# A change to a kernel

A Trainium2 kernel in raw Bass. Each change is traced through the code before it is run; then its result is given, and at the end why.

## The inputs

From the reference program:

~~~python
kernel_name = 'mk_xattn_ffn_d2_seqx_r4_1cfae7'
~~~

The reference program's inputs, by name, type and shape:

~~~text
x: float32 [4, 512, 512]
ctx_1024: float32 [4, 512, 256]
L0_xattn_Wq: float32 [128, 256]
L0_xattn_bq: float32 [128]
L0_xattn_Wk: float32 [128, 256]
L0_xattn_bk: float32 [128]
L0_ffn_w_router: float32 [512]
L0_ffn_wq: float32 [512, 2048]
L0_ffn_bq: float32 [2048]
L0_ffn_wk: float32 [512, 1024]
L0_ffn_bk: float32 [1024]
L0_ffn_wv: float32 [512, 1024]
L0_ffn_bv: float32 [1024]
L0_ffn_wo: float32 [2048, 512]
L0_ffn_w_gate: float32 [512, 2048]
L0_ffn_w_up: float32 [512, 2048]
L0_ffn_w_down: float32 [2048, 512]
L0_ffn_ln1_w: float32 [512]
L0_ffn_ln2_w: float32 [512]
L1_xattn_Wq: float32 [512, 512]
L1_xattn_bq: float32 [512]
L1_xattn_Wk: float32 [256, 512]
L1_xattn_bk: float32 [512]
L1_xattn_Wv: float32 [256, 512]
L1_xattn_bv: float32 [512]
L1_xattn_Wkv_dca: float32 [256, 1024]
L1_xattn_bkv_dca: float32 [1024]
L1_xattn_qn_w: float32 [32]
L1_xattn_qn_b: float32 [32]
L1_xattn_kn_w: float32 [32]
L1_xattn_kn_b: float32 [32]
L1_xattn_kn_dca_w: float32 [32]
L1_xattn_kn_dca_b: float32 [32]
L1_xattn_Wo: float32 [512, 512]
L1_xattn_bo: float32 [512]
L1_ffn_gate_w: float32 [512, 32]
L1_ffn_w_gate: float32 [32, 512, 352]
L1_ffn_w_up: float32 [32, 512, 352]
L1_ffn_w_down: float32 [32, 352, 512]
L1_ffn_sw_gate: float32 [512, 704]
L1_ffn_sw_up: float32 [512, 704]
L1_ffn_sw_down: float32 [704, 512]
~~~

## The kernel

This version passes the check below. Parts that the changes do not touch are left out, as marked.

~~~python
from contextlib import ExitStack
import numpy as np
import concourse.bass as bass
from concourse import mybir
F32 = mybir.dt.float32
F32R = mybir.dt.float32r
I32 = mybir.dt.int32
U32 = mybir.dt.uint32
ALU = mybir.AluOpType
ACT = mybir.ActivationFunctionType
AX = mybir.AxisListType
P = 128
# ... lines 13 to 23 left out
def sems(nc, c, prefix, names):
    made = [nc.alloc_semaphore(prefix + n) for n in names.split()]
    c.of_stage += made
    return made
# ... lines 28 to 43 left out
def load_constants(nc, c):
    with ExitStack() as stack:
        ctx_rows = sbuf(nc, stack, "ctx_rows", [P, 2, JT, CTX])
        const_loaded, ctx_even, ctx_odd, turned, copied = sems(
# ... lines 48 to 77 left out
def map_attention(nc, c):
    with ExitStack() as stack:
# ... lines 80 to 93 left out
        w_loaded, w_turned, w_copied = sems(nc, c, "a_", "w_loaded w_turned w_copied")
        x_loaded = sems(nc, c, "a_", " ".join(f"x_loaded{b}" for b in range(B)))
        var_ready, rstd_ready, xln_ready, xln_turned, xlnT_ready = sems(
            nc, c, "a_", "var_ready rstd_ready xln_ready xln_turned xlnT_ready")
        qk_ready, qkT_ready, energy_ready, max_ready, exp_ready, prob_ready = sems(
            nc, c, "a_", "qk_ready qkT_ready energy_ready max_ready exp_ready prob_ready")
        prob_turned, attT_ready, mixed, added, dve_chain = sems(
# ... lines 101 to 274 left out
def token_choice_ffn(nc, c):
# ... lines 276 to 284 left out
    with ExitStack() as kept:
# ... lines 286 to 294 left out
        heads_loaded, = sems(nc, c, "b_", "heads_loaded")
        with ExitStack() as stack:
# ... lines 297 to 315 left out
            router_loaded, loaded, var_ready, rstd_ready, score_ready, score_turned, score_T_ready, score_stored, scores_spread = sems(
                nc, c, "b_", "router_loaded loaded var_ready rstd_ready score_ready score_turned score_T_ready score_stored scores_spread")
            chosen_ready, slot_counted, hot_ready, gathered, hot_turned, chain_dve, gate_ready, gate_exp = sems(
                nc, c, "b_", "chosen_ready slot_counted hot_ready gathered hot_turned chain_dve gate_ready gate_exp")
# ... lines 320 to 340 left out
            def _(dve):
# ... lines 342 to 345 left out
                with dve.Fori(0, B) as b:
                    tiles = [bass.ds(b * JT + j, 1) for j in range(JT)]
# ... lines 348 to 360 left out
                with dve.Fori(0, B) as b:
                    for j in range(JT):
                        t = bass.ds(b * JT + j, 1)
# ... lines 364 to 368 left out
                with dve.Fori(0, B) as b:
                    dve.wait_ge(chain_dve, b + first)
                    of_batch = scores_of_batch[:, bass.ds(b, 1), :]
                    for j in range(JT):
                        t = bass.ds(b * JT + j, 1)
# ... lines 374 to 395 left out
                dve.wait_ge(gathered, 1)
# ... lines 397 to 423 left out
            def _(pe):
# ... lines 425 to 443 left out
                last.then_inc(gathered, 1)
# ... lines 445 to 447 left out
        def rms_turned(stack, pre, row, sq, which):
            ms = sbuf(nc, stack, pre + "ms", [P, GROUPS])
            squared, ms_ready, r_ready, row_ready, turned, hT_ready, chained = sems(
# ... lines 451 to 477 left out
        with ExitStack() as stack:
# ... lines 479 to 491 left out
            wo_even, wo_odd, bias_loaded, projected, biased_ready, qk_ready, qk_turned, qkT_ready = sems(
                nc, c, "b_", "wo_even wo_odd bias_loaded projected biased_ready qk_ready qk_turned qkT_ready")
            scored, max_ready, exp_ready, prob_ready, prob_turned, probT_ready, valued, oT_ready, out_ready, added = sems(
                nc, c, "b_", "scored max_ready exp_ready prob_ready prob_turned probT_ready valued oT_ready out_ready added")
            wo_loaded = [wo_even, wo_odd]
            turn_ready, masked, inverted = sems(nc, c, "b_", "turn_ready masked inverted")
# ... lines 498 to 516 left out
            def _(dve):
                rms_dve(dve)
                dve.wait_ge(bias_loaded, 4 * 16)
                def rotate(h, par):
                    dve.wait_ge(projected, h + 1)
                    for g in range(GROUPS):
                        last = nc.vector.tensor_tensor(qkv[:, par, g, :].unsqueeze(1), c.bank[g][:].unsqueeze(1),
                                                       bias[:, bass.ds(h, 1), :], ALU.add)
# ... lines 525 to 589 left out
            def _(pe):
                rms_pe(pe)
                pe.wait_ge(heads_loaded, 3 * CC * 16)
                def project(h, first=False):
                    if not first:
                        pe.wait_ge(biased_ready, h)
                    for g in range(GROUPS):
                        for k in range(CC):
                            last = nc.tensor.matmul(c.bank[g][:], hT[:, k, g * P:(g + 1) * P], w_heads[:, k, bass.ds(h, 1), :],
# ... lines 599 to 651 left out
        with ExitStack() as stack:
# ... lines 653 to 659 left out
            part_loaded = sems(nc, c, "b_", " ".join(f"part{n}_loaded" for n in range(PARTS)))
            gated, upped, silu_ready, mid_ready, mid_turned, midT_ready, out_ready = sems(
                nc, c, "b_", "gated upped silu_ready mid_ready mid_turned midT_ready mlp_ready")
            chain_dve, diff_ready, spread, landed = sems(nc, c, "b_", "chain3 diff_ready spread landed")
# ... lines 664 to 677 left out
            def _(dve):
# ... lines 679 to 694 left out
                for t in range(NT):
                    dve.wait_ge(spread, t + 1)
                    nc.vector.tensor_tensor(c.X[:, t, :], c.X[:, t, :], c.bank[t % 8][:], ALU.add).then_inc(landed, 1)
                    if t > 0:
                        row_stats(nc, dve, c, t - 1, landed, t)
                row_stats(nc, dve, c, NT - 1, landed, NT)
# ... lines 701 to 713 left out
            def _(pe):
# ... lines 715 to 747 left out
                for t in range(NT):
                    if t >= 8:
                        pe.wait_ge(landed, t - 7)
# ... lines 751 to 755 left out
def project_heads(nc, c):
# ... lines 757 to 759 left out
    with ExitStack() as stack:
# ... lines 761 to 781 left out
        q_loaded, loaded, kv_loaded, affine_loaded, var_ready, rstd_ready, rows_ready, rows_turned, rowsT_ready, ctx_ready = sems(
            nc, c, "x_", "q_loaded loaded kv_loaded affine_loaded var_ready rstd_ready rows_ready rows_turned rowsT_ready ctx_ready")
        q_weights_ready, kv_weights_ready, q_done, kv_done, q_copied, k_copied, hvar_ready, hrstd_ready, squared, dve_chain = sems(
            nc, c, "x_", "q_weights_ready kv_weights_ready q_done kv_done q_copied k_copied hvar_ready hrstd_ready squared dve_chain")
        q_scaled, k_scaled, zeroed, stored_even, stored_odd = sems(
# ... lines 787 to 963 left out
def context_attention(nc, c):
# ... lines 965 to 972 left out
    with ExitStack() as stack:
# ... lines 974 to 992 left out
        const_loaded, w_loaded, zeros_set, zeros_stored, sel_ready, blank_set = sems(
            nc, c, "y_", "const_loaded w_loaded zeros_set zeros_stored sel_ready blank_set")
        rows_even, rows_odd, v_even, v_odd = sems(nc, c, "y_", "rows_even rows_odd v_even v_odd")
        q_turned, k_turned, q_high, k_high, q_exact, k_exact, q_low, k_low = sems(
            nc, c, "y_", "q_turned k_turned q_high k_high q_exact k_exact q_low k_low")
        scored, max_ready, nmax_turned, nmaxT_ready, shifted, exp_ready, added_two, added_three = sems(
            nc, c, "y_", "scored max_ready nmax_turned nmaxT_ready shifted exp_ready added_two added_three")
        summed, sums_ready, inverted, scales_ready, main_valued, last_valued, main_scaled, last_scaled = sems(
            nc, c, "y_", "summed sums_ready inverted scales_ready main_valued last_valued main_scaled last_scaled")
        mixed, out_ready, added = sems(nc, c, "y_", "mixed out_ready added")
# ... lines 1003 to 1007 left out
        def _(sp):
# ... lines 1009 to 1021 left out
            LEAST = TOK * TOPK // P // JT
# ... lines 1023 to 1173 left out
        def _(pe):
# ... lines 1175 to 1262 left out
            for g in range(GROUPS + 6):
# ... lines 1264 to 1306 left out
                if GPB + 1 <= g < GROUPS + GPB + 1:
                    if g + 2 < GROUPS:
                        pe.wait_ge(exact_ready[1], g + 3)
                    elif here:
# ... lines 1311 to 1317 left out
TOPK = 6
# ... lines 1319 to 1321 left out
ROUTED_TILES = TOK * TOPK // P + E_
ROUTED_END = NT + ROUTED_TILES
TILES = ROUTED_END + NT
def route_tokens(nc, c, hs, slots, weights, tile_set, tiles_through):
    with ExitStack() as stack:
# ... lines 1327 to 1344 left out
        hot = sbuf(nc, stack, "r_hot", [P, TOPK, NT, E_])
# ... lines 1346 to 1349 left out
        slotsf = sbuf(nc, stack, "r_slotsf", [P, NT, TOPK])
# ... lines 1351 to 1358 left out
        loaded, var_ready, rstd_ready, rows_ready, rows_turned, rowsT_ready, gated, taken = sems(
            nc, c, "r_", "loaded var_ready rstd_ready rows_ready rows_turned rowsT_ready gated taken")
        exped, members_ready, counted, expert_ready, expert_turned, dve_chain, hs_stored, exp_ready, ones_set, hs_ready = sems(
# ... lines 1362 to 1377 left out
        def _(dve):
# ... lines 1379 to 1381 left out
            with dve.Fori(0, B) as b:
                for j in range(JT):
                    t = bass.ds(b * JT + j, 1)
# ... lines 1385 to 1387 left out
                for j in range(JT):
                    t = bass.ds(b * JT + j, 1)
# ... lines 1390 to 1393 left out
                nc.vector.tensor_scalar(score[:, bass.ds(b * JT, JT), :], c.bank[4][:, 0:JT * E_].rearrange("p (j e) -> p j e", j=JT),
# ... lines 1395 to 1420 left out
            link(nc.vector.reduce_sum(wsum[:], top[:, :, 0:TOPK], AX.X))
            link(nc.vector.reciprocal(wsum[:], wsum[:]))
            nc.vector.tensor_tensor(weights[:], top[:, :, 0:TOPK], wsum[:].unsqueeze(2).broadcast_to((P, NT, TOPK)), ALU.mult)
            wide = (P, NT, E_)
            for k in range(TOPK):
# ... lines 1426 to 1429 left out
            for k in range(2, TOPK):
                link(nc.vector.tensor_tensor(member[:], member[:], hot[:, k], ALU.add))
            link(nc.vector.memset(members_before[:, 0, :], 0.0))
            for t in range(1, NT):
                link(nc.vector.tensor_tensor(members_before[:, t, :], members_before[:, t - 1, :], member[:, t - 1, :], ALU.add))
            nc.vector.tensor_tensor(small[:], members_before[:, NT - 1, :], member[:, NT - 1, :], ALU.add).then_inc(members_ready, 1)
            dve.wait_ge(counted, 1)
            nc.vector.tensor_copy(place[:].rearrange("p t e -> p (t e)"), c.bank[5])
            link(nc.vector.tensor_copy(count[:], c.bank[6][:, 0:E_]))
            link(nc.vector.tensor_tensor(over[:], count[:].unsqueeze(2).broadcast_to((P, E_, NT)),
                                         steps[:].unsqueeze(1).broadcast_to((P, E_, NT)), ALU.is_gt))
            link(nc.vector.reduce_sum(tiles[:], over[:], AX.X))
            link(nc.vector.tensor_scalar(tiles[:], tiles[:], 1.0, None, ALU.max))
            link(nc.vector.tensor_tensor_scan(through[:], ones[:, 0:E_], tiles[:], 0.0, ALU.mult, ALU.add))
            link(nc.vector.tensor_tensor(first_slot[:], through[:], tiles[:], ALU.subtract))
            link(nc.vector.tensor_scalar(first_slot[:], first_slot[:], float(P), None, ALU.mult))
            link(nc.vector.tensor_scalar(small[:], through[:], part[:, 0:1], None, ALU.is_le, ALU.add, accum_out=expert_of[:]))
            nc.vector.tensor_scalar(expert_of[:], expert_of[:], float(E_ - 1), 1.0, ALU.min, ALU.add).then_inc(expert_ready, 1)
            link(nc.vector.tensor_tensor(place[:], place[:], first_slot[:].unsqueeze(1).broadcast_to(wide), ALU.add))
            for k in range(TOPK):
                link(nc.vector.tensor_tensor(work[:], hot[:, k], place[:], ALU.mult))
                link(nc.vector.reduce_sum(slotsf[:, :, k], work[:], AX.X))
            nc.vector.tensor_copy(slots[:], slotsf[:])
            nc.vector.tensor_scalar(tiles_through[:, 1:1 + E_], through[0:1, :], float(NT), None, ALU.add)
            nc.vector.tensor_scalar(tiles_through[:, 1 + E_:2 + E_], through[0:1, E_ - 1:E_], 1.0, 8.0, ALU.add, ALU.mult)
            nc.vector.memset(tiles_through[:, 0:1], NT)
            nc.vector.memset(tile_set[:, 0:NT], 0)
            nc.vector.memset(tile_set[:, ROUTED_END:], E_ + 1)
            dve.wait_ge(expert_turned, 1)
            nc.vector.tensor_copy(tile_set[:, NT:ROUTED_END], c.bank[7][0:1, 0:ROUTED_TILES])
        @block.scalar
        def _(act):
            with act.Fori(0, B) as b:
                act.wait_ge(rows_turned, b + 1)
                for k in range(CC):
                    last = nc.scalar.copy(rowsT[:, k, :], c.bank[k])
                last.then_inc(rowsT_ready, 1)
            act.wait_ge(taken, B)
            nc.scalar.activation(score[:], score[:], ACT.Exp).then_inc(exp_ready, 1)
        @block.tensor
        def _(pe):
            pe.wait_ge(loaded, 6 * 16)
            with pe.Fori(0, B) as b:
                pe.wait_ge(rows_ready, b + 1)
                for k in range(CC):
                    for j in range(JT):
                        last = nc.tensor.transpose(c.bank[k][:, j * P:(j + 1) * P], rows[:, j, k * P:(k + 1) * P], c.ident[:])
                last.then_inc(rows_turned, 1)
                pe.wait_ge(rowsT_ready, b + 1)
                for j in range(JT):
                    for k in range(CC):
                        last = nc.tensor.matmul(c.bank[4][:, j * E_:(j + 1) * E_], rowsT[:, k, j * P:(j + 1) * P], w_gate[:, k, :],
                                                start=(k == 0), stop=(k == CC - 1))
                last.then_inc(gated, 1)
            pe.wait_ge(ones_set, 1)
            pe.wait_ge(members_ready, 1)
            nc.tensor.matmul(c.bank[5], tri[:], member[:].rearrange("p t e -> p (t e)"), start=True, stop=False)
            nc.tensor.matmul(c.bank[5], ones[:], members_before[:].rearrange("p t e -> p (t e)"), start=False, stop=True)
            nc.tensor.matmul(c.bank[6][:, 0:E_], ones[:], small[:], start=True, stop=True).then_inc(counted, 1)
            pe.wait_ge(expert_ready, 1)
            nc.tensor.transpose(c.bank[7][0:1, 0:P], expert_of[:], c.ident[:]).then_inc(expert_turned, 1)
def expert_tiles(nc, c, hs, slots, weights, tile_set, tiles_through):
    ME = 3
    cuts = [0, P, 2 * P, M]
    LAST_M = M - 2 * P
    with ExitStack() as stack:
        ones = sbuf(nc, stack, "e_ones", [P, 1])
        gu_in = sbuf(nc, stack, "e_gu_in", [P, CC, 2 * M])
        d_in = sbuf(nc, stack, "e_d_in", [P, ME, D])
        gu_high, gu_low = [sbuf(nc, stack, f"e_gu_{part}", [P, 2, CC, 2 * M], F32R) for part in ("high", "low")]
        d_high, d_low = [sbuf(nc, stack, f"e_d_{part}", [P, 2, ME, D], F32R) for part in ("high", "low")]
        row = [sbuf(nc, stack, f"e_row{n}", [P, D]) for n in range(2)]
        rowT_high = [sbuf(nc, stack, f"e_rowT_high{n}", [P, CC, P], F32R) for n in range(2)]
        rowT_low = [sbuf(nc, stack, f"e_rowT_low{n}", [P, CC, P], F32R) for n in range(2)]
        silu = [sbuf(nc, stack, f"e_silu{n}", [P, M]) for n in range(2)]
        mid = [sbuf(nc, stack, f"e_mid{n}", [P, M]) for n in range(2)]
        midT_high = sbuf(nc, stack, "e_midT_high", [P, ME, P], F32R)
        midT_low = sbuf(nc, stack, "e_midT_low", [P, ME, P], F32R)
        y = [sbuf(nc, stack, f"e_y{n}", [P, D]) for n in range(2)]
        RING = 4
        held = [hs[:, n:n + 1, :] for n in range(NT)] + [c.ctxT[:, n // KC, n % KC:n % KC + 1, :] for n in range(B * KC)]
        gathered = [held[ring * TOPK:(ring + 1) * TOPK] for ring in range(RING)]
# ... lines 1512 to 1518 stand in the diff
        row_turned, rowT_high_ready, rowT_low_ready, gate_done, up_done, silu_ready, mid_ready, mid_turned = sems(
            nc, c, "e_", "row_turned rowT_high_ready rowT_low_ready gate_done up_done silu_ready mid_ready mid_turned")
        midT_high_ready, midT_low_ready, down_done, y_copied = sems(
            nc, c, "e_", "midT_high_ready midT_low_ready down_done y_copied")
        block = stack.enter_context(nc.Block())
        G, U, XT, HT, Y = [c.bank[0], c.bank[1]], [c.bank[2], c.bank[3]], c.bank[4], c.bank[5], [c.bank[6], c.bank[7]]
        @block.sync
        def _(sp):
            def load(n, gate, up, down, again=True):
                if again:
                    sp.wait_ge(gate_split, n)
                sp.dma_start(gu_in[:, :, 0:M], gate.rearrange("(k p) n -> p k n", p=P)).then_inc(gate_loaded, 16)
                if again:
                    sp.wait_ge(up_split, n)
                sp.dma_start(gu_in[:, :, M:2 * M], up.rearrange("(k p) n -> p k n", p=P)).then_inc(up_loaded, 16)
                if again:
                    sp.wait_ge(down_split, n)
                sp.dma_start(d_in[:, 0:2, :], down[0:2 * P, :].rearrange("(k p) n -> p k n", p=P)).then_inc(down_loaded, 16)
                sp.dma_start(d_in[0:LAST_M, 2, :], down[2 * P:M, :]).then_inc(down_loaded, 16)
            def shared(n, half, again=True):
                part = slice(half * M, (half + 1) * M)
                load(n, c.dram["L1_ffn_sw_gate"][:, part], c.dram["L1_ffn_sw_up"][:, part], c.dram["L1_ffn_sw_down"][part, :], again)
            shared(0, 0, again=False)
            with sp.Fori(0, E_) as e:
                load(e + 1, *(c.dram[w][bass.ds(e, 1)].rearrange("a k n -> (a k) n")
                              for w in ("L1_ffn_w_gate", "L1_ffn_w_up", "L1_ffn_w_down")))
            shared(E_ + 1, 1)
            for t in range(NT):
                sp.wait_ge(weighed, TOPK * (t + 1))
                sp.dma_start(c.out.rearrange("b (j p) d -> p (b j) d", p=P)[:, t, :], c.X[:, t, :]).then_inc(x_stored, 16)
            sp.wait_ge(x_stored, 16 * NT)
        @block.gpsimd
        def _(pool):
            def arrived(sem, n):
                pool.wait_ge(sem, n)
                pool.nop().then_inc(arrivals_seen, 1)
            def split(n, par):
                done = pool.value_load(tiles_through[0:1, bass.ds(n - 2, 1)], min_val=1, max_val=TILES)
                pool.wait_ge(up_done, done)
                arrived(gate_loaded, 16 * (n + 1))
                nc.gpsimd.tensor_tensor(gu_high[:, par, :, 0:M], gu_in[:, :, 0:M], ones[:].unsqueeze(2).broadcast_to((P, CC, M)), ALU.mult).then_inc(high_ready, 1)
                arrived(up_loaded, 16 * (n + 1))
                nc.gpsimd.tensor_tensor(gu_high[:, par, :, M:2 * M], gu_in[:, :, M:2 * M], ones[:].unsqueeze(2).broadcast_to((P, CC, M)), ALU.mult).then_inc(high_ready, 1)
                pool.wait_ge(high_ready, 3 * (n - 2) + 1)
                nc.gpsimd.tensor_tensor(gu_low[:, par, :, 0:M], gu_in[:, :, 0:M], gu_high[:, par, :, 0:M].bitcast(F32),
                                        ALU.subtract).then_inc(gate_split, 1)
                pool.wait_ge(high_ready, 3 * (n - 2) + 2)
                nc.gpsimd.tensor_tensor(gu_low[:, par, :, M:2 * M], gu_in[:, :, M:2 * M],
                                        gu_high[:, par, :, M:2 * M].bitcast(F32), ALU.subtract).then_inc(up_split, 1)
                pool.wait_ge(down_done, done)
                arrived(down_loaded, 32 * (n + 1))
                nc.gpsimd.tensor_tensor(d_high[:, par, 0:2, :], d_in[:, 0:2, :], ones[:].unsqueeze(2).broadcast_to((P, 2, D)), ALU.mult)
                nc.gpsimd.tensor_tensor(d_high[0:LAST_M, par, 2, :], d_in[0:LAST_M, 2, :], ones[0:LAST_M].broadcast_to((LAST_M, D)), ALU.mult).then_inc(high_ready, 1)
                pool.wait_ge(high_ready, 3 * (n - 2) + 3)
                nc.gpsimd.tensor_tensor(d_low[:, par, 0:2, :], d_in[:, 0:2, :], d_high[:, par, 0:2, :].bitcast(F32), ALU.subtract)
                nc.gpsimd.tensor_tensor(d_low[0:LAST_M, par, 2, :], d_in[0:LAST_M, 2, :],
                                        d_high[0:LAST_M, par, 2, :].bitcast(F32), ALU.subtract).then_inc(down_split, 1)
            nc.gpsimd.memset(ones[:], 1.0).then_inc(ones_set, 1)
            pool.wait_ge(ones_set, 1)
            for t in range(NT):
                for k in range(TOPK):
                    nc.gpsimd.indirect_dma_start(c.dram["d_sorted"], bass.IndirectOffsetOnAxis(ap=slots[:, t, k:k + 1], axis=0),
                                                 hs[:, t, :], None).then_inc(scattered, 16)
            with pool.Fori(1, E_ // 2 + 1) as n:
                for par in range(2):
                    split(n * 2 + par, par)
            pool.wait_ge(scattered, NT * TOPK * 16)
            real = pool.value_load(tiles_through[0:1, 1 + E_:2 + E_], min_val=8, max_val=16 * (ROUTED_TILES // 2))
            for par in range(2):
                pool.wait_ge(y_stored[par], real)
                pool.nop().then_inc(arrivals_seen, 1)
            for t in range(NT):
# ... lines 1591 to 1598 stand in the diff
                    (down_loaded, down_split, 32, [(d_in[:, 0:2, :], d_high[:, par, 0:2, :], d_low[:, par, 0:2, :]),
                                                   (d_in[0:LAST_M, 2, :], d_high[0:LAST_M, par, 2, :], d_low[0:LAST_M, par, 2, :])]))
        hs_tiles = c.dram["d_hs"].rearrange("(t p) d -> p t d", p=P)
        sorted_tiles = c.dram["d_sorted"].rearrange("(t p) d -> p t d", p=P)
        y_tiles = c.dram["d_y"].rearrange("(t p) d -> p t d", p=P)
        @block.scalar
        def _(act):
            def load(source, t, par):
                act.dma_start(row[par][:].unsqueeze(1), source[:, bass.ds(t, 1), :]).then_inc(row_loaded[par], 16)
            def silus(i, par):
                act.wait_ge(gate_done, i + 1)
                nc.scalar.activation(silu[par][:], G[par][:, 0:M], ACT.Silu).then_inc(silu_ready, 1)
            def copy_rowT(i, par):
                act.wait_ge(row_turned, i + 1)
                nc.scalar.copy(rowT_high[par][:], XT.rearrange("p (k n) -> p k n", k=CC)).then_inc(rowT_high_ready, 1)
            def copy_midT(i):
                act.wait_ge(mid_turned, i + 1)
                nc.scalar.copy(midT_high[:, 0:2, :], HT[:, 0:2 * P].rearrange("p (k n) -> p k n", k=2))
                nc.scalar.copy(midT_high[0:LAST_M, 2, :], HT[0:LAST_M, 2 * P:3 * P]).then_inc(midT_high_ready, 1)
            def store(i, par):
                act.wait_ge(y_copied, i + 1)
                act.dma_start(y_tiles[:, bass.ds(i - NT, 1), :], y[par][:].unsqueeze(1)).then_inc(y_stored[par], 16)
            def steps(i, par, more=True, source=None, t=None, stores=True, old=True):
                silus(i, par)
                if old:
                    copy_midT(i - 1)
                if more:
                    copy_rowT(i + 1, 1 - par)
                if source is not None:
                    load(source, t, 1 - par)
                if stores:
                    store(i - 2, par)
            def high_parts(n):
                for loaded, _, count, tiles in pieces(n):
                    act.wait_ge(loaded, count * (n + 1))
                    for whole, high, _ in tiles:
                        last = nc.scalar.copy(high, whole)
                    last.then_inc(sets_high, 1)
            load(hs_tiles, 0, 0)
            load(hs_tiles, 1, 1)
            copy_rowT(0, 0)
            load(hs_tiles, 2, 0)
            high_parts(0)
            for i in range(2):
                steps(i, i, source=hs_tiles, t=i + 3, stores=False, old=(i > 0))
            high_parts(1)
            with act.Fori(1, NT // 2 - 2) as n:
                for par in range(2):
                    steps(n * 2 + par, par, source=hs_tiles, t=n * 2 + par + 3, stores=False)
            for i in range(NT - 4, NT + 2):
                if i + 3 < NT:
                    steps(i, i % 2, source=hs_tiles, t=i + 3, stores=False)
                else:
                    if i + 3 == NT:
                        act.wait_ge(scattered, NT * TOPK * 16)
                    steps(i, i % 2, source=sorted_tiles, t=i + 3 - NT, stores=False)
            with act.Fori(NT // 2 + 1, ROUTED_END // 2 - 2) as n:
                for par in range(2):
                    steps(n * 2 + par, par, source=sorted_tiles, t=n * 2 + par + 3 - NT)
            for i in range(ROUTED_END - 4, ROUTED_END + 2):
                if i + 3 < ROUTED_END:
                    steps(i, i % 2, source=sorted_tiles, t=i + 3 - NT)
                else:
                    steps(i, i % 2, source=hs_tiles, t=i + 3 - ROUTED_END)
            with act.Fori(ROUTED_END // 2 + 1, TILES // 2 - 2) as n:
                for par in range(2):
                    steps(n * 2 + par, par, source=hs_tiles, t=n * 2 + par + 3 - ROUTED_END, stores=False)
            for i in range(TILES - 4, TILES):
                if i + 3 < TILES:
                    steps(i, i % 2, source=hs_tiles, t=i + 3 - ROUTED_END, stores=False)
                else:
                    steps(i, i % 2, more=(i + 1 < TILES), stores=False)
            copy_midT(TILES - 1)
        @block.vector
        def _(dve):
            def low_rowT(i, par):
                dve.wait_ge(rowT_high_ready, i + 1)
                nc.vector.tensor_tensor(rowT_low[par][:], XT.rearrange("p (k n) -> p k n", k=CC),
                                        rowT_high[par][:].bitcast(F32), ALU.subtract).then_inc(rowT_low_ready, 1)
            def low_midT(i):
                dve.wait_ge(midT_high_ready, i + 1)
                nc.vector.tensor_tensor(midT_low[:, 0:2, :], HT[:, 0:2 * P].rearrange("p (k n) -> p k n", k=2),
                                        midT_high[:, 0:2, :].bitcast(F32), ALU.subtract)
                nc.vector.tensor_tensor(midT_low[0:LAST_M, 2, :], HT[0:LAST_M, 2 * P:3 * P],
                                        midT_high[0:LAST_M, 2, :].bitcast(F32), ALU.subtract).then_inc(midT_low_ready, 1)
            def multiply(i, par):
                dve.wait_ge(silu_ready, i + 1)
                dve.wait_ge(up_done, i + 1)
                nc.vector.tensor_tensor(mid[par][:], silu[par][:], U[par][:, 0:M], ALU.mult).then_inc(mid_ready, 1)
            def copy_y(i, par, stored=None):
                dve.wait_ge(down_done, i + 1)
                if stored is not None:
                    dve.wait_ge(y_stored[par], stored)
                nc.vector.tensor_copy(y[par][:], Y[par]).then_inc(y_copied, 1)
            def add_y(i, par, t):
                dve.wait_ge(down_done, i + 1)
                x = c.X[:, bass.ds(t, 1), :]
                nc.vector.tensor_tensor(x, x, Y[par].unsqueeze(1), ALU.add).then_inc(y_copied, 1)
# ... lines 1697 to 1703 stand in the diff
                        dve.wait_ge(weighed, t * TOPK + k)
                    nc.vector.scalar_tensor_tensor(x, gathered[ring][k], weights[:, bass.ds(t, 1), k:k + 1], x,
                                                   ALU.mult, ALU.add).then_inc(weighed, 1)
            def low_parts(n):
                for p, (_, split, _, tiles) in enumerate(pieces(n)):
                    dve.wait_ge(sets_high, 3 * n + p + 1)
                    for whole, high, low in tiles:
                        last = nc.vector.tensor_tensor(low, whole, high.bitcast(F32), ALU.subtract)
                    last.then_inc(split, 1)
            def steps(i, par, more=True, weighs=None, ring=None):
                low_midT(i - 1)
                if more:
                    low_rowT(i + 1, 1 - par)
                if weighs is not None:
                    weigh(weighs, ring, 0, TOPK // 2)
                multiply(i, par)
                if weighs is not None:
                    weigh(weighs, ring, TOPK // 2, TOPK)
            low_rowT(0, 0)
            low_parts(0)
            low_rowT(1, 1)
            multiply(0, 0)
            for i in range(1, 4):
                steps(i, i % 2)
                add_y(i - 1, (i - 1) % 2, i - 1)
                if i == 2:
                    low_parts(1)
            with dve.Fori(2, NT // 2) as n:
                for par in range(2):
                    steps(n * 2 + par, par)
                    add_y(n * 2 + par - 1, 1 - par, n * 2 + par - 1)
            for i in range(NT, NT + 4):
                steps(i, i % 2)
                if i == NT:
                    add_y(i - 1, 1, i - 1)
                else:
                    copy_y(i - 1, (i - 1) % 2, 16 if i == NT + 3 else None)
            with dve.Fori(NT // 2 + 2, ROUTED_END // 2) as n:
                for par in range(2):
                    steps(n * 2 + par, par)
                    copy_y(n * 2 + par - 1, 1 - par, 16 * (n - NT // 2 - 1 + par))
            for i in range(ROUTED_END, ROUTED_END + LAG):
                steps(i, i % 2)
                if i == ROUTED_END:
                    copy_y(i - 1, 1, 16 * (ROUTED_TILES // 2 - 1))
                else:
                    add_y(i - 1, (i - 1) % 2, i - 1 - ROUTED_END)
            LOOPED = (NT - LAG - 2) // RING * RING
            with dve.Fori(0, LOOPED // RING) as n:
                for ring in range(RING):
                    i = n * RING + (ROUTED_END + LAG + ring)
                    steps(i, ring % 2, weighs=n * RING + ring, ring=ring)
                    add_y(i - 1, 1 - ring % 2, i - 1 - ROUTED_END)
            for t in range(LOOPED, NT - LAG):
                i = ROUTED_END + LAG + t
                steps(i, i % 2, more=(i + 1 < TILES), weighs=t, ring=t % RING)
                add_y(i - 1, (i - 1) % 2, i - 1 - ROUTED_END)
            low_midT(TILES - 1)
            add_y(TILES - 1, 1, NT - 1)
            for t in range(NT - LAG, NT):
                weigh(t, t % RING, 0, TOPK)
        @block.tensor
        def _(pe):
            def turn_row(i, par, loads):
                pe.wait_ge(row_loaded[par], loads)
                for k in range(CC):
                    last = nc.tensor.transpose(XT[:, k * P:(k + 1) * P], row[par][:, k * P:(k + 1) * P], c.ident[:])
                last.then_inc(row_turned, 1)
            def turn_mid(i, par):
                pe.wait_ge(mid_ready, i + 1)
                for k in range(ME):
                    n = cuts[k + 1] - cuts[k]
                    last = nc.tensor.transpose(HT[0:n, k * P:(k + 1) * P], mid[par][:, cuts[k]:cuts[k + 1]], c.ident[:])
                last.then_inc(mid_turned, 1)
            def product(bank, par, buffer, at, low_parts=None):
                for k in range(CC):
                    for part, w in enumerate((gu_high, gu_low)):
                        nc.tensor.matmul(bank[:, 0:M].unsqueeze(1), rowT_high[par][:, k, :],
                                         w[:, bass.ds(buffer, 1), k, at:at + M], start=(k == 0 and part == 0), stop=False)
                if low_parts is not None:
                    pe.wait_ge(rowT_low_ready, low_parts)
                for k in range(CC):
                    last = nc.tensor.matmul(bank[:, 0:M].unsqueeze(1), rowT_low[par][:, k, :],
                                            gu_high[:, bass.ds(buffer, 1), k, at:at + M],
                                            start=False, stop=(k == CC - 1))
                return last
            def down(i, par, e, before=None):
# ... lines 1791 to 1795 left out
                for k in range(ME):
                    n = cuts[k + 1] - cuts[k]
                    for part, w in enumerate((d_high, d_low)):
                        nc.tensor.matmul(Y[par].unsqueeze(1), midT_high[0:n, k, :], w[0:n, bass.ds(buffer, 1), k, :],
                                         start=(k == 0 and part == 0), stop=False)
                pe.wait_ge(midT_low_ready, i + 1)
                for k in range(ME):
                    n = cuts[k + 1] - cuts[k]
                    last = nc.tensor.matmul(Y[par].unsqueeze(1), midT_low[0:n, k, :], d_high[0:n, bass.ds(buffer, 1), k, :],
                                            start=False, stop=(k == ME - 1))
                last.then_inc(down_done, 1)
            def set_of(i):
                return pe.value_load(tile_set[0:1, bass.ds(i, 1)], min_val=0, max_val=E_ + 1)
# ... lines 1809 to 1837 left out
def routed_ffn(nc, c):
    with ExitStack() as stack:
        slots = sbuf(nc, stack, "f_slots", [P, NT, TOPK], U32)
        weights = sbuf(nc, stack, "f_weights", [P, NT, TOPK])
# ... lines 1842 to 1844 left out
        route_tokens(nc, c, hs, slots, weights, tile_set, tiles_through)
        expert_tiles(nc, c, hs, slots, weights, tile_set, tiles_through)
def build(nc, aps, out):
# ... lines 1848 to 1851 left out
    with ExitStack() as stack:
# ... lines 1853 to 1859 left out
        half_set, = sems(nc, c, "g_", "half_set")
# ... lines 1861 to 1871 left out
def shape_tables():
# ... lines 1873 to 1875 left out
    slots = np.arange(2 * P)
    causal = np.stack([slots[None, :] <= (g * P + p)[:, None] for g in range(2)], 1)
# ... lines 1878 to 1914 left out
~~~

## The check

Each version is built for the chip and then run in the instruction-level simulator with its race detector on. The run must end, and the outputs must be finite and agree with the reference within bounds. A version can fail by a data race, a semaphore race, a deadlock, NaN or inf, wrong values, a read of memory that it has not written, or a refusal by the build. The simulator fills memory that was never written with NaN and refuses most reads of bytes that still belong to an earlier tile. The race detector takes semaphore waits and drains, with what follows from them, as order. Queue order serves between TensorE's matmuls and transposes, except in the row-tile case below; on another engine it does not order a compute instruction's write after an earlier compute instruction's read, whatever the distance. It also counts as data races, when nothing orders them, two engines on one PSUM bank and 32-partition quadrant, reads included; two matmuls from different row tiles of one tiling mode into one bank and quadrant; and two Pool instructions in which different Q7 cores both read or both write the same 16 partitions, the cores being counted from each operand's start partition. A wait on an engine's compute instruction covers its earlier compute instructions. Most reads of SBUF or PSUM bytes last written under another tensor's name are refused, padding included.

## Change 1, to the kernel above

~~~diff
--- before.py
+++ after.py
@@ -1512,7 +1512,7 @@
         LAG = 2
         row_even, row_odd, y_even, y_odd, scattered = sems(nc, c, "e_", "row_even row_odd y_even y_odd scattered")
         weighed, x_stored, sets_high = sems(nc, c, "e_", "weighed x_stored sets_high")
-        gathered_in = sems(nc, c, "e_", " ".join(f"gathered{n}" for n in range(RING)))
+        gathered_in = [sems(nc, c, "e_", f"gathered{n}_even gathered{n}_odd") for n in range(RING)]
         row_loaded, y_stored = [row_even, row_odd], [y_even, y_odd]
         gate_loaded, up_loaded, down_loaded, arrivals_seen, ones_set, high_ready, gate_split, up_split, down_split = sems(
             nc, c, "e_", "gate_loaded up_loaded down_loaded arrivals_seen ones_set high_ready gate_split up_split down_split")
@@ -1591,8 +1591,12 @@
                 if t >= RING:
                     pool.wait_ge(weighed, TOPK * (t - RING + 1))
                 for k in range(TOPK):
+                    if k >= 2:
+                        pool.wait_ge(gathered_in[t % RING][k % 2], 16 * (t // RING * (TOPK // 2) + k // 2))
+                    elif t >= 1:
+                        pool.wait_ge(gathered_in[(t - 1) % RING][k % 2], 16 * ((t - 1) // RING + 1) * TOPK // 2)
                     nc.gpsimd.indirect_dma_start(gathered[t % RING][k][:, 0, :], None, c.dram["d_y"],
-                                                 bass.IndirectOffsetOnAxis(ap=slots[:, t, k:k + 1], axis=0)).then_inc(gathered_in[t % RING], 16)
+                                                 bass.IndirectOffsetOnAxis(ap=slots[:, t, k:k + 1], axis=0)).then_inc(gathered_in[t % RING][k % 2], 16)
         def pieces(par):
             return ((gate_loaded, gate_split, 16, [(gu_in[:, :, 0:M], gu_high[:, par, :, 0:M], gu_low[:, par, :, 0:M])]),
                     (up_loaded, up_split, 16, [(gu_in[:, :, M:2 * M], gu_high[:, par, :, M:2 * M], gu_low[:, par, :, M:2 * M])]),
@@ -1697,7 +1701,8 @@
             def weigh(t, ring, first, last):
                 if first == 0:
                     dve.wait_ge(y_copied, ROUTED_END + t + 1)
-                    dve.wait_ge(gathered_in[ring], TOPK * 16 * ((t - ring) // RING + 1))
+                    for landed in gathered_in[ring]:
+                        dve.wait_ge(landed, TOPK // 2 * 16 * ((t - ring) // RING + 1))
                 x = c.X[:, bass.ds(t, 1), :]
                 for k in range(first, last):
                     if k > 0:
~~~

### Trace

1. Hunks in order.
   - Hunk 1: `gathered_in` becomes four lists of two semaphores (`gathered{n}_even`, `gathered{n}_odd`), eight where four stood.
   - Hunk 2: the gather loop on the Pool queue gains a wait before every gather except t=0 with k=0 and k=1. Each gather's `.then_inc(..., 16)` goes to the semaphore of its ring slot and k parity.
   - Hunk 3: `weigh` waits on both parities for 48 per use of the ring slot, where it waited for 96 on one.
   - No tile, PSUM bank or shape moves.

2. Allocation. `sems` returns the list `made`, so `gathered_in[r][p]` is one semaphore and `for landed in gathered_in[ring]` runs over two. The names are distinct. The printed `expert_tiles` calls go from 37 semaphores to 41. The Trainium skill gives 256 per NeuronCore. Each batch is appended to `c.of_stage`; what is done with that list is in left-out lines. The stage total cannot be formed across them, but the growth is four.

3. First trips on Pool, t=0. k=0 and k=1 take no new wait. k=2 waits even >= 16*(0*3+1)=16, which only the k=0 gather provides. k=3 waits odd >= 16, k=4 even >= 32, k=5 odd >= 32. After the trip each parity ends at 48. Every target counts gathers already issued, so no wait looks forward.

4. t=1. k=0 and k=1 take the `elif`: `gathered_in[0][k % 2]` >= 16*(0+1)*6//2 = 48. Does the precedence hold? Multiplication and floor division go left to right: 96//2=48, the full count of three gathers. k=2 then waits ring 1 even >= 16.

5. Middle trip, t=4 (ring 0 again). `weighed` >= 6*(4-4+1)=6 first, then k=0 and k=1 wait ring 3 for 16*(3//4+1)*6//2=48. k=2 waits ring 0 even >= 16*(1*3+1)=64, which is 48 from t=0 plus the k=0 gather. k=4 waits 80, and the slot ends at 96. At t=5 the wait is 16*(4//4+1)*6//2=96, agreeing.

6. Can different increments meet one wait? The Trainium skill warns that two DMAs in flight on one semaphore can fill a count early. Here the second gather of a parity within a trip is issued only after the first reached its full 16. The first gather of trip t+4 into the slot comes after trip t+1 waited for the slot's full count. At most one DMA is therefore outstanding per semaphore, and each threshold has one set of increments.

7. DVE side. `weigh(t, ring, 0, ...)` waits 48*((t-ring)//RING+1): t=0 gives 48, t=4 gives 96, matching step 5. In the loop t is `n * RING + ring`, and the same expression now scales by 48. Can the count run past the target before DVE waits? Gathers for t+4 wait on `weighed` >= 6*(t+1), which DVE reaches only by completing weigh(t). All six gathers are covered, since k=0,2,4 and k=1,3,5 are each counted. The later call with `first` equal to 3 skips the waits but follows on the same queue, behind the first half.

8. Does a changed order expose data? The targets `gathered[t % RING][k]` and source `d_y` are unchanged, and the `y_stored` waits before the loop remain. Reuse of a slot still sits behind `weighed`. Tile reads by `scalar_tensor_tensor` follow the two waits. No new bytes are read.

9. Hang check. Pool's new waits need only its own earlier DMAs. Pool does no other work after this loop in the printed lines, so nothing else is held up. DVE's weigh(0) needs the gathers of t=0, none of which needs `weighed`. Gathers of t=4 need weigh(0), and weigh(4) comes later on DVE. There is no cycle. For the last trip, t=NT-1, DVE waits on both full counts in the final `weigh` calls, so no gather is left unobserved.

10. Is a bare wait before an indirect DMA enough, when `arrived` adds a `nop` with an increment? The existing `pool.wait_ge(weighed, ...)` stands bare before the same gather, and the check takes semaphore waits as order. Two waits in a row before k=0 at t>=4 do not need a fused form: `up_done` and the `arrived` wait already stand in a row on Pool. Any uses of `gathered_in` in the left-out lines are not visible.

11. Weighing. No fault was found. The riskiest access is the read of `gathered[ring][k]` by `scalar_tensor_tensor`, closed by the loop waiting 48 per use on each parity, with one gather outstanding per semaphore. A pass is forecast, with the remaining doubt on the unseen semaphore handling.

Verdict before the run: it passes the check (chance of passing: 90 in 100).

### Result

The version passed the check. It also gave the right result on a Trainium2 chip.

## Why change 1 passed

A near version failed with a semaphore race:

~~~text
SemaphoreRace: Pool (I-7780) waits for semaphore $126 e_gathered0 >= 16, which can be met by Pool (I-7774) (incremented it to 16) and also by Pool (I-7777) (incremented it to 32): on hardware the wait may pass after either.
~~~

From that version to this one:

~~~diff
--- before.py
+++ after.py
@@ -1513,5 +1513,5 @@
         row_even, row_odd, y_even, y_odd, scattered = sems(nc, c, "e_", "row_even row_odd y_even y_odd scattered")
         weighed, x_stored, sets_high = sems(nc, c, "e_", "weighed x_stored sets_high")
-        gathered_in = sems(nc, c, "e_", " ".join(f"gathered{n}" for n in range(RING)))
+        gathered_in = [sems(nc, c, "e_", f"gathered{n}_even gathered{n}_odd") for n in range(RING)]
         row_loaded, y_stored = [row_even, row_odd], [y_even, y_odd]
         gate_loaded, up_loaded, down_loaded, arrivals_seen, ones_set, high_ready, gate_split, up_split, down_split = sems(
@@ -1593,9 +1593,9 @@
                 for k in range(TOPK):
                     if k >= 2:
-                        pool.wait_ge(gathered_in[t % RING], 16 * (t // RING * TOPK + k - 1))
+                        pool.wait_ge(gathered_in[t % RING][k % 2], 16 * (t // RING * (TOPK // 2) + k // 2))
                     elif t >= 1:
-                        pool.wait_ge(gathered_in[(t - 1) % RING], 16 * ((t - 1) // RING * TOPK + TOPK + k - 1))
+                        pool.wait_ge(gathered_in[(t - 1) % RING][k % 2], 16 * ((t - 1) // RING + 1) * TOPK // 2)
                     nc.gpsimd.indirect_dma_start(gathered[t % RING][k][:, 0, :], None, c.dram["d_y"],
-                                                 bass.IndirectOffsetOnAxis(ap=slots[:, t, k:k + 1], axis=0)).then_inc(gathered_in[t % RING], 16)
+                                                 bass.IndirectOffsetOnAxis(ap=slots[:, t, k:k + 1], axis=0)).then_inc(gathered_in[t % RING][k % 2], 16)
         def pieces(par):
             return ((gate_loaded, gate_split, 16, [(gu_in[:, :, 0:M], gu_high[:, par, :, 0:M], gu_low[:, par, :, 0:M])]),
@@ -1702,5 +1702,6 @@
                 if first == 0:
                     dve.wait_ge(y_copied, ROUTED_END + t + 1)
-                    dve.wait_ge(gathered_in[ring], TOPK * 16 * ((t - ring) // RING + 1))
+                    for landed in gathered_in[ring]:
+                        dve.wait_ge(landed, TOPK // 2 * 16 * ((t - ring) // RING + 1))
                 x = c.X[:, bass.ds(t, 1), :]
                 for k in range(first, last):
~~~

The easiest place to break was the throttle itself. It keeps two gathers in flight, one per parity, and a wait meant for one must not be met by the other.

What keeps it right is `.then_inc(gathered_in[t % RING][k % 2], 16)` together with the wait before it. At t=0, k=2 waits even >= 16. Only the k=0 gather has incremented that semaphore, because k=1 counts on the odd one. k=4 waits 32, after k=2 was issued behind the wait for 16. Across trips, k=0 and k=1 wait for the previous slot's full 48 per use, so no semaphore has two gathers outstanding.

The near version counted both parities on one semaphore. Its k=2 wait was `16 * (t // RING * TOPK + k - 1)`, which is 16 at t=0 with k=0 and k=1 both in flight. The message says this: `e_gathered0 >= 16` can be met by I-7774, to 16, and also by I-7777, to 32. These are likely the gathers k=0 and k=1.

The deciding rule is in the message, and the Trainium skill's DMA page gives the mechanism: two DMAs in flight on one semaphore can fill the count before the first has landed.

The trace in hindsight. The forecast was right. Step 6 decided it: "At most one DMA is therefore outstanding per semaphore". That is the property the near version lacked, and steps 3 to 5 supply its numbers. Recounted, 16, 32 and 48 at t=0, 64, 80 and 96 at t=4, and 48 and 96 for the `elif` at t=1 and t=5 all hold.

Step 2 is false: "from 37 semaphores to 41". The printed names in `expert_tiles` number 5+3+4+9+8+4=33, now 37. The growth of four is right and the verdict is unaffected.

Steps 2 and 10 rested on left-out lines about `c.of_stage` and other uses of `gathered_in`. The pass settles both doubts for the simulator, and the right result on the chip shows the run completed there too.

To carry over. When DMAs are throttled by waiting for an older one while a newer one is in flight, check that the two count on different semaphores, and that each count a wait names is reached before a DMA beyond that count is issued on its semaphore, including across ring slots.
